# A change to a kernel

A Trainium2 kernel in raw Bass. Each change is traced through the code before it is run; then its result is given, and at the end why.

## The inputs

From the reference program:

~~~python
kernel_name = 'mk_xattn_ffn_d2_seqx_r4_d37f6e'
~~~

The reference program's inputs, by name, type and shape:

~~~text
x: float32 [8, 512, 256]
ctx_1024: float32 [8, 512, 256]
L0_xattn_ig_kernel: float32 [768, 4]
L0_xattn_ig_bias: float32 [4]
L0_xattn_fg_kernel: float32 [768, 4]
L0_xattn_fg_bias: float32 [4]
L0_xattn_outnorm_weight: float32 [4, 64]
L0_ffn_w1: float32 [256, 1024]
L0_ffn_b1: float32 [1024]
L0_ffn_w2: float32 [1024, 256]
L0_ffn_b2: float32 [256]
L1_xattn_W_Query: float32 [256, 1024]
L1_xattn_W_Key: float32 [256, 1024]
L1_xattn_W_Value: float32 [256, 1024]
L1_xattn_W_Output: float32 [1024, 256]
L1_xattn_B_Query: float32 [1024]
L1_xattn_B_Key: float32 [1024]
L1_xattn_B_Value: float32 [1024]
L1_xattn_B_Output: float32 [256]
L1_ffn_gate_w: float32 [8, 256]
L1_ffn_w1: float32 [8, 256, 256]
L1_ffn_w2: float32 [8, 256, 256]
~~~

## The kernel

This version passes the check below. Parts that the changes do not touch are left out, as marked.

~~~python
from contextlib import ExitStack
import concourse.bass as bass
from concourse import mybir
F32 = mybir.dt.float32
BF16 = mybir.dt.bfloat16
I32 = mybir.dt.int32
U32 = mybir.dt.uint32
ALU = mybir.AluOpType
ACT = mybir.ActivationFunctionType
AX = mybir.AxisListType
ds = bass.ds
P = 128
B, S, D = 8, 512, 256
N = B * S
TPB = S // P
NT = N // P
DC = D // P
MH, MD = 4, 64
F = 1024
FC = F // P
AH, AD = 16, 64
HP = AH // 2
E, EF = 8, 256
CAP = N // E
CT = CAP // P
ROW = D + E
SPARE = P
# ... lines 28 to 30 left out
def sems(ctx, nc, phase, names):
    return {n: ctx.enter_context(nc.semaphore(f"{phase}_{n}")) for n in names.split()}
def wait_apart(eng, sem, value):
    eng.wait_ge(sem, value)
    eng.nop(nofuse=True)
def norm_batch_dve(dve, s, i, x_all, tmp, wait_free):
    for t in range(TPB):
        ins = dve.bn_stats(tmp["stats"][:, t, :], x_all[:, ds(i * TPB + t, 1), :].rearrange("p a d -> p (a d)"))
    ins.then_inc(s["stats"], 1)
    wait_apart(dve, s["stats"], i + 1)
    for t in range(TPB):
        ins = dve.bn_aggr(tmp["mv"][:, t, :], tmp["stats"][:, t, :])
    ins.then_inc(s["mv"], 1)
    dve.wait_ge(s["mv"], i + 1)
    dve.tensor_scalar(tmp["ve"][:, :], tmp["mv"][:, :, 1], LN_EPS, None, ALU.add).then_inc(s["ve"], 1)
    wait_free()
    dve.wait_ge(s["rstd"], i + 1)
    for t in range(TPB):
        ins = dve.tensor_scalar(tmp["xn"][:, t, :], x_all[:, ds(i * TPB + t, 1), :].rearrange("p a d -> p (a d)"),
                                tmp["mv"][:, t, 0:1], tmp["rstd"][:, t:t + 1], ALU.subtract, ALU.mult)
    ins.then_inc(s["xn"], 1)
def norm_batch_pool(pool, s, i, tmp, minus_half):
    wait_apart(pool, s["ve"], i + 1)
    pool.tensor_tensor(tmp["rstd"][:, :], tmp["ve"][:, :], minus_half[:, 0:TPB], ALU.pow).then_inc(s["rstd"], 1)
def norm_tmp(sb, count):
    return [{"stats": sb(f"stats{n}", [P, TPB, 6], F32), "mv": sb(f"mv{n}", [P, TPB, 2], F32),
             "ve": sb(f"ve{n}", [P, TPB], F32), "rstd": sb(f"rstd{n}", [P, TPB], F32),
             "xn": sb(f"xn{n}", [P, TPB, D], F32)} for n in range(count)]
def allocator(ctx, nc, phase):
# ... lines 60 to 75 stand in the diff
                pool.memset(c["sel"][:, :, :], 0.0)
                pool.memset(c["lower"][:, :], 1.0)
                pool.memset(c["ones_row"][:, :], 1.0)
                pool.memset(c["ones_bf"][:, :], 1.0)
                pool.memset(c["minus_half"][:, :], -0.5)
                pool.memset(c["earlier"][:, :, :], 1.0).then_inc(s["zero"], 1)
                pool.wait_ge(s["zero"], 1)
# ... lines 83 to 88 left out
                pool.affine_select(out=c["earlier"][:, :, :], in_=c["earlier"][:, :, :], compare_op=ALU.is_gt,
                                   fill=0.0, base=0, pattern=[[1, E], [-1, E]], channel_multiplier=0)
                pool.iota(c["slot"][:, :], pattern=[[1, P]], base=0, channel_multiplier=0,
                          allow_small_or_imprecise_dtypes=True)
                pool.iota(c["part"][:, :], pattern=[[0, 1]], base=0, channel_multiplier=1,
                          allow_small_or_imprecise_dtypes=True)
# ... lines 95 to 101 stand in the diff
    with ExitStack() as ctx:
        sb = allocator(ctx, nc, "mg")
        tmp = norm_tmp(sb, 2)
        ctx_s = sb("ctx", [P, 2, TPB, D], F32)
        gk_in = sb("gk_in", [P, 3 * DC, 2 * MH], F32)
        gate_w = sb("gate_w", [P, 2 * DC, GW], F32)
        gbias = sb("gbias", [GW, 1], F32)
        own = sb("own", [GW, B, S], F32)
        ig, fg, absf, efg, lfg, cums, g, gmax, logmax, floor = (
            sb(n, [R, S], F32) for n in "ig fg absf efg lfg cums g gmax logmax floor".split())
        ps = ctx.enter_context(nc.psum_tensor("mg_ps", [P, 8, 512], F32))
        XN_BANK, CTX_BANK, GATE_BANK, COL_BANK = 0, 2, 4, 6
        s = sems(ctx, nc, "mg", "w bias wset gw ctx0 ctx1 stats mv ve rstd xn xn_turned ctx_turned xnT ctxT gates own own_stored "
                 "ig_in fg_in rows act_rows cols_ps cols max_stored")
        cv = ctx_in.rearrange("b (t p) d -> b p t d", p=P)
        ident = c["ident"]
        BANKS_FREE = 2
        with nc.Block() as block:
            @block.sync
            def _(sp):
# ... lines 122 to 124 left out
                def store_gates(i):
                    sp.wait_ge(s["own"], BANKS_FREE + i + 1)
# ... lines 127 to 152 left out
            def _(pool):
                pool.memset(gbias[:, :], 0.0).then_inc(s["wset"], 1)
                with pool.Fori(0, B // 2) as pair:
                    for par in range(2):
                        norm_batch_pool(pool, s, pair * 2 + par, tmp[par], c["minus_half"])
# ... lines 158 to 201 left out
            def _(act):
                def keep_turned(i):
                    act.wait_ge(s["xn_turned"], i + 1)
                    for k in range(DC):
                        ins = act.copy(xnT_all[:, k, ds(i * S, S)], ps[:, XN_BANK + k, :])
                    ins.then_inc(s["xnT"], 1)
                    act.wait_ge(s["ctx_turned"], i + 1)
                    for k in range(DC):
                        ins = act.copy(ctxT_all[:, k, ds(i * S, S)], ps[:, CTX_BANK + k, :])
                    ins.then_inc(s["ctxT"], 1)
# ... lines 212 to 224 left out
                act.wait_ge(s["rows"], 1)
# ... lines 226 to 228 left out
                act.wait_ge(s["rows"], 6)
                act.activation(floor[:, :], logmax[:, :], ACT.Exp, scale=-1.0).then_inc(s["act_rows"], 1)
            @block.vector
            def _(dve):
                dve.sem_inc(s["own"], BANKS_FREE)
                dve.memset(gate_w[:, :, :], 0.0).then_inc(s["gw"], 1)
                dve.wait_ge(s["gw"], 1)
                dve.wait_ge(s["w"], 16 * 2)
                for half in range(2):
                    src = gk_in[:, :, MH * half:MH * half + MH]
                    dst = gate_w[:, :, 32 * half:32 * half + MH]
# ... lines 240 to 246 stand in the diff
                        i = pair * 2 + par
                        norm_batch_dve(dve, s, i, x_all, tmp[par], lambda: dve.wait_ge(s["xn_turned"], i - 1))
                def row(ins, k):
                    ins.then_inc(s["rows"], 1)
                    dve.wait_ge(s["rows"], k)
# ... lines 252 to 258 left out
                row(dve.tensor_tensor_scan(cums[:, :], c["ones_row"][0:R, :], fg[:, :], 0.0, ALU.mult, ALU.add), 3)
# ... lines 260 to 263 left out
                dve.tensor_copy(cols[:, :, :, :], ps[:, COL_BANK, 0:2 * TPB * R].rearrange(
                    "p (a t r) -> p a t r", a=2, t=TPB)).then_inc(s["cols"], 1)
def mlstm_mix(nc, c, x_all, xnT_all, ctxT_all, cols, max_rows, ctx_in, outnorm):
    OFF = [0, 512, 896, 1152]
    LEN = [S - P * t for t in range(TPB)]
    PACK = sum(LEN)
    U = MH * B
    with ExitStack() as ctx:
        sb = allocator(ctx, nc, "mm")
# ... lines 273 to 284 left out
        ps = ctx.enter_context(nc.psum_tensor("mm_ps", [P, 8, 512], F32))
        M_BANK, C_BANK, H_BANK, TURN_BANK = 0, 2, 5, 7
# ... lines 287 to 309 left out
        with nc.Block() as block:
# ... lines 311 to 403 left out
                    pool.tensor_tensor(nrm[:, 7, :], nrm[:, 6, :], c["minus_half"][:, 0:MH * TPB],
                                       ALU.pow).then_inc(s["fin_pow"], 1)
# ... lines 406 to 425 left out
            def _(dve):
                def weigh(u, i, par, h):
                    dve.wait_ge(s["d_masked"], TPB * (u + 1))
                    wait_count(dve, s["pv"], u - 1)
                    for bank in range(3):
                        dve.wait_ge(s["c_ps"], u * 3 + bank + 1)
                        lo, n = OFF[bank], (LEN[bank] if bank < 2 else LEN[2] + LEN[3])
# ... lines 433 to 464 left out
                def slot(i, par, h):
                    for k, stage in ((-2, keep_head), (0, weigh)):
                        at = unit_at(i, par, h, k)
                        if at:
                            stage(*at)
# ... lines 470 to 523 stand in the diff
        tmp_in, tmp_out = norm_tmp(sb, 2)
        w1_s = sb("w1", [P, DC, F], F32)
        w2_s = sb("w2", [P, FC, D], F32)
# ... lines 527 to 529 left out
        ps = ctx.enter_context(nc.psum_tensor("mlp_ps", [P, 8, 512], F32))
        H_BANK, Y_BANK, TURN_BANK = 0, 4, 6
        YB = TPB // 2
        s = sems(ctx, nc, "mlp", "w h_ps hT y_ps y b")
        s_in = sems(ctx, nc, "mli", "stats mv ve rstd xn turned out")
        s_out = sems(ctx, nc, "mlo", "stats mv ve rstd xn turned out")
        FREE_AT_START = [s["y"], s["y_ps"], s_in["turned"], s_out["turned"], s_out["out"]]
        def every_row(eng, step):
            step(0, first=True)
            with eng.Fori(1, B - 1) as i:
                step(i)
            step(B - 1, last=True)
        with nc.Block() as block:
            @block.sync
            def _(sp):
                sp.dma_start(w1_s[:, :, :], w1.rearrange("(c p) f -> p c f", p=P)).then_inc(s["w"], 16)
                sp.dma_start(w2_s[:, :, :], w2.rearrange("(c p) d -> p c d", p=P)).then_inc(s["w"], 16)
                sp.dma_start(b1_s[:, :], b1.rearrange("(c p) -> p c", p=P), allow_slow_non_contiguous=True).then_inc(s["w"], 16)
                sp.dma_start(b2_s[:, :], b2.rearrange("(a d) -> a d", a=1).broadcast_to([P, D])).then_inc(s["w"], 16)
            @block.gpsimd
            def _(pool):
                def step(i, first=False, last=False):
                    if not last:
                        norm_batch_pool(pool, s_in, i + 1, tmp_in, c["minus_half"])
                    norm_batch_pool(pool, s_out, i, tmp_out, c["minus_half"])
                norm_batch_pool(pool, s_in, 0, tmp_in, c["minus_half"])
                every_row(pool, step)
            @block.tensor
            def _(pe):
                def turn(sn, i, tmp):
                    pe.wait_ge(sn["xn"], i + 1)
                    for k in range(DC):
                        for t in range(TPB):
                            ins = pe.transpose(ps[:, TURN_BANK + k, P * t:P * t + P], tmp["xn"][:, t, P * k:P * k + P],
                                               c["ident"][:, :])
                    ins.then_inc(sn["turned"], 1)
                def step(i, first=False, last=False):
# ... lines 567 to 596 left out
                def keep_turned(sn, i):
                    act.wait_ge(sn["turned"], i + 2)
                    for k in range(DC):
                        ins = act.copy(xnT_all[:, k, ds(i * S, S)], ps[:, TURN_BANK + k, :])
                    ins.then_inc(sn["out"], 1)
                def step(i, first=False, last=False):
                    act.wait_ge(s["y_ps"], YB * i + 1)
                    for f in range(FC):
                        act.wait_ge(s["h_ps"], FC * i + f + 1)
                        act.activation(hT[:, f, :], ps[:, H_BANK + f % 4, :], ACT.Gelu, bias=b1_s[:, f:f + 1]
                                       ).then_inc(s["hT"], 1)
                    if not last:
                        keep_turned(s_in, i + 1)
                    if not first:
                        keep_turned(s_out, i - 1)
# ... lines 612 to 638 left out
def attention(nc, c, x_all, xnT_all, ctxT_all, Wq, Wk, Wv, Wo, Bq, Bk, Bv, Bo):
# ... lines 640 to 642 left out
    with ExitStack() as ctx:
        sb = allocator(ctx, nc, "at")
# ... lines 645 to 661 left out
        ps = ctx.enter_context(nc.psum_tensor("at_ps", [P, 8, 512], F32))
        S_BANK, T_BANK, A_BANK, O_BANK, Y_BANK = 0, 2, 4, 6, 7
# ... lines 664 to 672 left out
        def every_unit(eng, body, begin_pair=None):
# ... lines 674 to 691 left out
        with nc.Block() as block:
# ... lines 693 to 751 left out
                def turn(u, j, first=False):
                    pe.wait_ge(s["pn"], NBL * u + j + 1)
                    if j >= 2:
                        wait_turned_copies(pe, u, j - 1)
                    elif not first:
                        wait_turned_copies(pe, u - 1, NBL - 1 + j)
                    for t in range(TPB):
                        ins = pe.transpose(ps[:, T_BANK + j % 2, P * t:P * t + P], Pr[:, j % 4, P * t:P * t + P],
                                           c["ident"][:, :])
                    ins.then_inc(s["t_ps"], 1)
# ... lines 762 to 848 left out
            def _(pool):
                def body(u, par, first=False, last=False, switch=None, drain=False):
                    if drain:
                        return
                    for j in range(NBL):
                        wait_apart(pool, s["rinv"], NBL * u + j + 1)
                        pool.tensor_scalar(Pr[:, j % 4, :], Pr[:, j % 4, :], rinv[:, j % 4:j % 4 + 1], 1.0,
                                           ALU.mult, ALU.mult).then_inc(s["pn"], 1)
                every_unit(pool, body)
            @block.vector
            def _(dve):
# ... lines 860 to 889 left out
                def add_out(u, half):
                    dve.wait_ge(s["y_ps"], 2 * u + half + 1)
                    xv = x_all[:, ds((u % B) * TPB + 2 * half, 2), :].rearrange("p t d -> p (t d)")
# ... lines 893 to 931 left out
                every_unit(dve, body)
                dve.wait_ge(s["x"], 2 * U)
# ... lines 934 to 960 stand in the diff
        pos = sb("pos", [P, NT, E], F32)
        need = sb("need", [P, E], F32)
# ... lines 963 to 966 left out
        rhs = sb("rhs", [P, 2, NT, 3, CT], BF16)
        got = sb("got", [P, 3, CT], F32)
# ... lines 969 to 975 stand in the diff
        def over_e(a):
            return a.rearrange("p (t a) -> p t a", a=1).broadcast_to([P, NT, E])
# ... lines 978 to 1025 stand in the diff
                                        stop=t == NT - 1)
# ... lines 1027 to 1048 stand in the diff
                v(dve.tensor_reduce(red[:, 1, :], lg[:, :, :], AX.X, ALU.add))
                v(dve.reciprocal(red[:, 2, :], red[:, 1, :]))
# ... lines 1051 to 1084 stand in the diff
                    v(dve.tensor_copy(tot[:, :, :], ps[:, 3, 0:NE].rearrange("p (t e) -> p e t", e=E)))
                    for e in range(E):
                        ins = dve.tensor_tensor_scan(offs[:, e, 1:NT + 1], c["ones_row"][:, 0:NT], tot[:, e, :], 0.0,
                                                     ALU.mult, ALU.add)
                    v(ins)
# ... lines 1090 to 1096 stand in the diff
                v(dve.tensor_tensor(t1[:, :, :], t1[:, :, :], pos[:, :, :], ALU.mult))
                v(dve.tensor_tensor(t1[:, :, :], t1[:, :, :], t2[:, :, :], ALU.add))
                v(dve.tensor_tensor(final[:, :, :], t1[:, :, :], sel[:, :, :], ALU.mult))
                dve.tensor_copy(flat(mask_b), flat(final)).then_inc(s["built"], 1)
# ... lines 1101 to 1110 left out
                v(dve.tensor_scalar(c["spare"][:, :], c["part"][:, :], float(N), None, ALU.add))
                def build(e):
# ... lines 1113 to 1119 left out
                                        c["tile_no"][:, :].rearrange("p (t a) -> p t a", a=1).broadcast_to([P, NT, CT]),
                                        ALU.mult))
                    v(dve.tensor_scalar(rhs[:, e % 2, :, 1, :], is_chunk[:, :, :], c["part"][:, 0:1], None, ALU.mult))
                    dve.tensor_copy(rhs[:, e % 2, :, 2, :], is_chunk[:, :, :]).then_inc(s["built"], 1)
                def read(e):
                    dve.wait_ge(s["slot_ps"], e + 1)
# ... lines 1126 to 1131 left out
                    v(dve.scalar_tensor_tensor(out=idx_put[:, e, :], in0=away[:, :], scalar=c["spare"][:, 0:1],
                                               in1=tok[:, :], op0=ALU.mult, op1=ALU.add))
                for e in range(E + 1):
                    if e < E:
# ... lines 1136 to 1142 stand in the diff
        w1_in = sb("w1_in", [P, 2, EC, D], F32)
        w2_in = sb("w2_in", [P, 2, DC, EF], F32)
# ... lines 1145 to 1149 left out
        xT = sb("xT", [P, 2, DC, CAP], F32)
        hT = sb("hT", [P, EC, CAP], F32)
        y = sb("y", [P, 2, CT, D], F32)
        ps = ctx.enter_context(nc.psum_tensor("ex_ps", [P, 8, 512], F32))
        W_BANK, X_BANK, H_BANK, Y_BANK = 0, 2, 4, 6
        s = sems(ctx, nc, "ex", "w0 w1 ix ix_put got0 got1 w_ps wT x_ps xT sc h_ps hT y_ps y put landed")
# ... lines 1156 to 1161 left out
        def is_first(e):
            return isinstance(e, int) and e == 0
        def is_last(e):
            return isinstance(e, int) and e == E - 1
        with nc.Block() as block:
# ... lines 1167 to 1181 left out
            def _(pool):
# ... lines 1183 to 1194 left out
                def step(e, par):
# ... lines 1196 to 1199 left out
                    pool.sem_inc(s["landed"], 1)
# ... lines 1201 to 1204 left out
                    for t in range(CT):
                        pool.indirect_dma_start(
# ... lines 1207 to 1212 stand in the diff
            def _(pe):
                def turn_weights(e, par):
# ... lines 1215 to 1227 left out
                def turn_tokens(e, par):
                    pe.wait_ge(s[f"got{par}"], 16 * CT * (e // 2 + 1))
                    if not is_first(e):
                        pe.wait_ge(s["xT"], e)
# ... lines 1232 to 1236 left out
                def step(e, par):
# ... lines 1238 to 1261 left out
            def _(act):
                def keep_tokens(e, par):
                    act.wait_ge(s["x_ps"], e + 1)
                    for k in range(DC):
                        ins = act.copy(xT[:, par, k, :], ps[:, X_BANK + k, :])
                    ins.then_inc(s["xT"], 1)
                def step(e, par):
                    if not is_first(e):
                        act.wait_ge(s["y_ps"], e)
                    for f in range(EC):
                        act.wait_ge(s["h_ps"], EC * e + f + 1)
                        act.activation(hT[:, f, :], ps[:, H_BANK + f, :], ACT.Gelu).then_inc(s["hT"], 1)
                    if not is_last(e):
                        keep_tokens(e + 1, 1 - par)
                keep_tokens(0, 0)
                every_expert(act, step)
            @block.vector
            def _(dve):
# ... lines 1280 to 1286 left out
                def step(e, par):
# ... lines 1288 to 1299 left out
                    for t in range(CT):
                        ins = dve.tensor_scalar(y[:, par, t, :],
                                                ps[:, Y_BANK + t // 2, D * (t % 2):D * (t % 2) + D],
                                                sc[:, t:t + 1], None, ALU.mult)
# ... lines 1304 to 1325 stand in the diff
        s = sems(ctx, nc, "fi", "y0 y1 sum out")
        yv = ysum[0:N, :].rearrange("(t p) d -> p t d", p=P)
        ov = out.rearrange("b (t p) d -> p (b t) d", p=P)
        with nc.Block() as block:
            @block.sync
            def _(sp):
                for i in range(B):
                    if i >= 2:
                        sp.wait_ge(s["sum"], i - 1)
                    sp.dma_start(y[:, i % 2, :, :], yv[:, i * TPB:(i + 1) * TPB, :]).then_inc(s[f"y{i % 2}"], 16)
            @block.vector
            def _(dve):
                for i in range(B):
                    dve.wait_ge(s[f"y{i % 2}"], 16 * (i // 2 + 1))
                    xv = x_all[:, i * TPB:(i + 1) * TPB, :]
                    dve.tensor_tensor(xv, xv, y[:, i % 2, :, :], ALU.add).then_inc(s["sum"], 1)
            @block.scalar
            def _(act):
                for i in range(B):
                    act.wait_ge(s["sum"], i + 1)
                    act.dma_start(ov[:, i * TPB:(i + 1) * TPB, :], x_all[:, i * TPB:(i + 1) * TPB, :]).then_inc(s["out"], 16)
                act.wait_ge(s["out"], 16 * B)
def build(nc, a, rows, ysum, gate_rows, max_rows, out):
    with ExitStack() as ctx:
        sb = allocator(ctx, nc, "k")
        x_all = sb("x", [P, NT, D], F32)
        c = {"ident": sb("ident", [P, P], F32), "sel": sb("sel", [MH, MH, P], F32), "lower": sb("lower", [P, P], F32),
# ... lines 1353 to 1371 stand in the diff
                          a["L0_xattn_outnorm_weight"])
            mlp(nc, c, x_all, xnT_all, a["L0_ffn_w1"], a["L0_ffn_b1"], a["L0_ffn_w2"], a["L0_ffn_b2"])
# ... lines 1374 to 1390 stand in the diff
        "L1_xattn_W_Key", "L1_xattn_W_Value", "L1_xattn_W_Output", "L1_xattn_B_Query", "L1_xattn_B_Key",
        "L1_xattn_B_Value", "L1_xattn_B_Output", "L1_ffn_gate_w", "L1_ffn_w1", "L1_ffn_w2"]
def kernel(**inputs):
# ... lines 1394 to 1402 left out
    rows = nc.dram_tensor("rows", (N, ROW), F32, kind="Internal").ap()
    ysum = nc.dram_tensor("ysum", (N + SPARE, D), F32, kind="Internal").ap()
    out = nc.dram_tensor("out_0", (B, S, D), F32, kind="ExternalOutput").ap()
    gate_rows = nc.dram_tensor("gate_rows", (2, B, MH, S), F32, kind="Internal").ap()
    max_rows = nc.dram_tensor("max_rows", (B, MH, S), F32, kind="Internal").ap()
# ... lines 1408 to 1410 left out
~~~

## The check

Each version is built for the chip and then run in the instruction-level simulator with its race detector on. The run must end, and the outputs must be finite and agree with the reference within bounds. A version can fail by a data race, a semaphore race, a deadlock, NaN or inf, wrong values, a read of memory that it has not written, or a refusal by the build. The simulator fills memory that was never written with NaN and refuses most reads of bytes that still belong to an earlier tile.

## Change 1, to the kernel above

~~~diff
--- before.py
+++ after.py
@@ -60,16 +60,34 @@
     def sb(name, shape, dt):
         return ctx.enter_context(nc.sbuf_tensor(f"{phase}_{name}", shape, dt))
     return sb
-def setup(nc, c, x, x_all):
+def setup(nc, c, long, x, x_all, ysum):
     with ExitStack() as ctx:
-        s = sems(ctx, nc, "st", "x zero fill")
+        s = sems(ctx, nc, "st", "zeros zero fill lower")
         with nc.Block() as block:
             @block.sync
             def _(sp):
                 xv = x.rearrange("b (t p) d -> p (b t) d", p=P)
-                for i in range(B):
-                    sp.dma_start(x_all[:, i * TPB:(i + 1) * TPB, :], xv[:, i * TPB:(i + 1) * TPB, :]).then_inc(s["x"], 16)
-                sp.wait_ge(s["x"], 16 * B)
+                sp.dma_start(x_all[:, 0:TPB, :], xv[:, 0:TPB, :]).then_inc(long["x_first"], 16)
+            @block.scalar
+            def _(act):
+                xv = x.rearrange("b (t p) d -> p (b t) d", p=P)
+                for i in range(1, B):
+                    act.dma_start(x_all[:, i * TPB:(i + 1) * TPB, :], xv[:, i * TPB:(i + 1) * TPB, :]
+                                  ).then_inc(long["x_rest"], 16)
+                act.wait_ge(s["zeros"], 1)
+                for part in range((N + SPARE) // P // E + 1):
+                    rows_left = min(E * P, N + SPARE - part * E * P)
+                    act.dma_start(ysum[part * E * P:part * E * P + rows_left, :].rearrange("(t p) d -> p t d", p=P),
+                                  c["zeros"][:, 0:rows_left // P, :]).then_inc(long["cleared"], 16)
+            @block.vector
+            def _(dve):
+                dve.memset(c["zeros"][:, :, :], 0.0).then_inc(s["zeros"], 1)
+                dve.memset(c["group"][:, :], 0.0).then_inc(s["zeros"], 1)
+                dve.wait_ge(s["zeros"], 2)
+                for g in range(P // NT):
+                    dve.memset(c["group"][NT * g:NT * g + NT, NT * g:NT * g + NT], 1.0)
+                dve.wait_ge(s["fill"], 1)
+                dve.tensor_copy(c["lower_bf"][:, :], c["lower"][:, :]).then_inc(s["lower"], 1)
             @block.gpsimd
             def _(pool):
                 pool.memset(c["ident"][:, :], 0.0)
@@ -95,7 +113,7 @@
                 pool.iota(c["tile_no"][:, :], pattern=[[1, NT]], base=0, channel_multiplier=0,
                           allow_small_or_imprecise_dtypes=True).then_inc(s["fill"], 1)
                 pool.wait_ge(s["fill"], 1)
-def mlstm_gates(nc, c, x_all, xnT_all, ctxT_all, cols, gate_rows, max_rows, ctx_in, ig_kernel, ig_bias, fg_kernel,
+def mlstm_gates(nc, c, long, x_all, xnT_all, ctxT_all, cols, gate_rows, max_rows, ctx_in, ig_kernel, ig_bias, fg_kernel,
                 fg_bias):
     R = MH * B
     GW = 36
@@ -240,7 +258,9 @@
                     dve.tensor_copy(dst[:, 0:DC, :], src[:, 0:DC, :]).then_inc(s["gw"], 1)
                     dve.tensor_tensor(dst[:, DC:2 * DC, :], src[:, DC:2 * DC, :], src[:, 2 * DC:3 * DC, :],
                                       ALU.add).then_inc(s["gw"], 1)
+                dve.wait_ge(long["x_first"], 16)
                 norm_batch_dve(dve, s, 0, x_all, tmp[0], lambda: None)
+                dve.wait_ge(long["x_rest"], 16 * (B - 1))
                 norm_batch_dve(dve, s, 1, x_all, tmp[1], lambda: None)
                 with dve.Fori(1, B // 2) as pair:
                     for par in range(2):
@@ -470,54 +490,6 @@
                     if h and not (isinstance(i, int) and i == 0):
                         finish_heads(i - 1, 1 - par, h - 1)
                 every_slot(dve, slot)
-def norm_and_turn(nc, c, phase, x_all, xnT_all, rows=None):
-    with ExitStack() as ctx:
-        sb = allocator(ctx, nc, phase)
-        tmp = norm_tmp(sb, 1)[0]
-        ps = ctx.enter_context(nc.psum_tensor(f"{phase}_ps", [P, DC, 512], F32))
-        s = sems(ctx, nc, phase, "stats mv ve rstd xn turned out stored")
-        FREE_AT_START = "turned stored out".split()
-        with nc.Block() as block:
-            @block.gpsimd
-            def _(pool):
-                with pool.Fori(0, B) as i:
-                    norm_batch_pool(pool, s, i, tmp, c["minus_half"])
-            @block.vector
-            def _(dve):
-                for name in FREE_AT_START:
-                    dve.sem_inc(s[name], 1)
-                with dve.Fori(0, B) as i:
-                    def wait_free():
-                        dve.wait_ge(s["turned"], i + 1)
-                        if rows is not None:
-                            dve.wait_ge(s["stored"], 16 * i + 1)
-                    norm_batch_dve(dve, s, i, x_all, tmp, wait_free)
-            @block.tensor
-            def _(pe):
-                with pe.Fori(0, B) as i:
-                    pe.wait_ge(s["xn"], i + 1)
-                    pe.wait_ge(s["out"], i + 1)
-                    for k in range(DC):
-                        for t in range(TPB):
-                            ins = pe.transpose(ps[:, k, P * t:P * t + P], tmp["xn"][:, t, P * k:P * k + P],
-                                               c["ident"][:, :])
-                    ins.then_inc(s["turned"], 1)
-            @block.scalar
-            def _(act):
-                with act.Fori(0, B) as i:
-                    act.wait_ge(s["turned"], i + 2)
-                    for k in range(DC):
-                        ins = act.copy(xnT_all[:, k, ds(i * S, S)], ps[:, k, :])
-                    ins.then_inc(s["out"], 1)
-            if rows is not None:
-                @block.sync
-                def _(sp):
-                    rv = rows.rearrange("(b t p) d -> b p t d", p=P, t=TPB)
-                    with sp.Fori(0, B) as i:
-                        sp.wait_ge(s["xn"], i + 1)
-                        sp.dma_start(rv[ds(i, 1), :, :, 0:D].rearrange("a p t d -> p (a t) d"),
-                                     tmp["xn"][:, :, :]).then_inc(s["stored"], 16)
-                    sp.wait_ge(s["stored"], 16 * B + 1)
 def mlp(nc, c, x_all, xnT_all, w1, b1, w2, b2):
     with ExitStack() as ctx:
         sb = allocator(ctx, nc, "mlp")
@@ -934,27 +906,134 @@
                 with dve.Fori(0, NT) as t:
                     xv = x_all[:, ds(t, 1), :].rearrange("p a d -> p (a d)")
                     dve.tensor_tensor(xv, xv, bo_s[:, :], ALU.add).then_inc(s["bo_add"], 1)
-def router(nc, c, xnT_all, gate_w, rows, prob, final, idx_get, idx_put, valid):
+def logits(nc, c, x_all, gate_w, rows, lg):
+    with ExitStack() as ctx:
+        sb = allocator(ctx, nc, "lo")
+        tmp = norm_tmp(sb, 2)
+        gw = sb("gw", [E, D], F32)
+        gT = sb("gT", [P, DC, E], F32)
+        xT = sb("xT", [P, 2, DC, S], F32)
+        ps = ctx.enter_context(nc.psum_tensor("lo_ps", [P, 8, 512], F32))
+        TURN_BANK, L_BANK, G_BANK = 0, 4, 6
+        s = sems(ctx, nc, "lo", "gw gT_ps gT stats mv ve rstd xn turned xT l_ps lg stored0 stored1")
+        def every_row(step):
+            def looped(eng):
+                step(0, 0)
+                with eng.Fori(0, B // 2 - 1) as pair:
+                    step(pair * 2 + 1, 1)
+                    step(pair * 2 + 2, 0)
+                step(B - 1, 1)
+            return looped
+        def is_first(i):
+            return isinstance(i, int) and i == 0
+        with nc.Block() as block:
+            @block.sync
+            def _(sp):
+                rv = rows.rearrange("(b t p) d -> b p t d", p=P, t=TPB)
+                def step(i, par):
+                    sp.wait_ge(s["xn"], i + 1)
+                    sp.dma_start(rv[ds(i, 1), :, :, 0:D].rearrange("a p t d -> p (a t) d"),
+                                 tmp[par]["xn"][:, :, :]).then_inc(s[f"stored{par}"], 16)
+                sp.dma_start(gw[:, :], gate_w).then_inc(s["gw"], 16)
+                every_row(step)(sp)
+                sp.wait_ge(s["stored0"], 16 * B // 2)
+                sp.wait_ge(s["stored1"], 16 * B // 2)
+            @block.gpsimd
+            def _(pool):
+                every_row(lambda i, par: norm_batch_pool(pool, s, i, tmp[par], c["minus_half"]))(pool)
+            @block.vector
+            def _(dve):
+                def step(i, par):
+                    def wait_free():
+                        if not is_first(i) and not (isinstance(i, int) and i == 1):
+                            dve.wait_ge(s["turned"], i - 1)
+                            dve.wait_ge(s[f"stored{par}"], 16 * (i // 2))
+                    norm_batch_dve(dve, s, i, x_all, tmp[par], wait_free)
+                dve.wait_ge(s["gT_ps"], 1)
+                dve.tensor_copy(gT[:, :, :], ps[:, G_BANK, 0:DC * E].rearrange("p (k e) -> p k e", k=DC)
+                                ).then_inc(s["gT"], 1)
+                step(0, 0)
+                step(1, 1)
+                with dve.Fori(1, B // 2) as pair:
+                    step(pair * 2, 0)
+                    step(pair * 2 + 1, 1)
+            @block.tensor
+            def _(pe):
+                def turn(i, par):
+                    pe.wait_ge(s["xn"], i + 1)
+                    for k in range(DC):
+                        for t in range(TPB):
+                            ins = pe.transpose(ps[:, TURN_BANK + DC * par + k, P * t:P * t + P],
+                                               tmp[par]["xn"][:, t, P * k:P * k + P], c["ident"][:, :])
+                    ins.then_inc(s["turned"], 1)
+                def map_gates(i, par):
+                    pe.wait_ge(s["xT"], i + 1)
+                    if not (isinstance(i, int) and i < 2):
+                        pe.wait_ge(s["lg"], i - 1)
+                    for t in range(TPB):
+                        for k in range(DC):
+                            ins = pe.matmul(ps[:, L_BANK + par, E * t:E * t + E], xT[:, par, k, P * t:P * t + P],
+                                            gT[:, k, :], start=k == 0, stop=k == DC - 1)
+                    ins.then_inc(s["l_ps"], 1)
+                pe.wait_ge(s["gw"], 16)
+                for k in range(DC):
+                    ins = pe.transpose(ps[:, G_BANK, E * k:E * k + E], gw[:, P * k:P * k + P], c["ident"][0:E, 0:E])
+                ins.then_inc(s["gT_ps"], 1)
+                pe.wait_ge(s["gT"], 1)
+                turn(0, 0)
+                turn(1, 1)
+                map_gates(0, 0)
+                turn(2, 0)
+                map_gates(1, 1)
+                with pe.Fori(1, B // 2 - 1) as pair:
+                    turn(pair * 2 + 1, 1)
+                    map_gates(pair * 2, 0)
+                    turn(pair * 2 + 2, 0)
+                    map_gates(pair * 2 + 1, 1)
+                turn(B - 1, 1)
+                map_gates(B - 2, 0)
+                map_gates(B - 1, 1)
+            @block.scalar
+            def _(act):
+                def keep_turned(i, par):
+                    act.wait_ge(s["turned"], i + 1)
+                    for k in range(DC):
+                        ins = act.copy(xT[:, par, k, :], ps[:, TURN_BANK + DC * par + k, :])
+                    ins.then_inc(s["xT"], 1)
+                def keep_logits(i, par):
+                    act.wait_ge(s["l_ps"], i + 1)
+                    act.copy(lg[:, ds(i * TPB, TPB), :],
+                             ps[:, L_BANK + par, 0:TPB * E].rearrange("p (t e) -> p t e", e=E)).then_inc(s["lg"], 1)
+                keep_turned(0, 0)
+                with act.Fori(0, B // 2 - 1) as pair:
+                    keep_turned(pair * 2 + 1, 1)
+                    keep_logits(pair * 2, 0)
+                    keep_turned(pair * 2 + 2, 0)
+                    keep_logits(pair * 2 + 1, 1)
+                keep_turned(B - 1, 1)
+                keep_logits(B - 2, 0)
+                keep_logits(B - 1, 1)
+def router(nc, c, lg, rows, prob, final, idx_get, idx_put, valid):
     with ExitStack() as ctx:
         sb = allocator(ctx, nc, "ro")
-        gw = sb("gw", [E, D], F32)
-        gT = sb("gT", [P, DC, E], F32)
-        lT = sb("lT", [E, S], F32)
-        lg = sb("lg", [P, NT, E], F32)
         red = sb("red", [P, 3, NT], F32)
         pair_a = sb("pair_a", [P, NT, E, E], F32)
-        pair_b = sb("pair_b", [P, NT, E, E], F32)
         before = sb("before", [P, NT, E], F32)
         rank = sb("rank", [P, NT, E], F32)
         sel = sb("sel", [P, NT, E], F32)
-        key = sb("key", [P, NT, E], F32)
+        key_e = sb("key", [P, E, NT], F32)
+        key_rows = sb("key_rows", [P, 2, P], F32)
+        below = sb("below", [P, P], F32)
+        T2 = sb("T2", [P, 2], F32)
+        cand = sb("cand", [P, 2], F32)
+        step = sb("step", [P, 2], F32)
+        cnt2 = sb("cnt2", [P, 2], F32)
+        T_diag = sb("T_diag", [P, E], F32)
         t1 = sb("t1", [P, NT, E], F32)
         t2 = sb("t2", [P, NT, E], F32)
         cnt = sb("cnt", [P, E], F32)
         cnt_b = sb("cnt_b", [P, E], BF16)
         T = sb("T", [P, E], F32)
-        cand = sb("cand", [P, E], F32)
-        step = sb("step", [P, E], F32)
         mask_b = sb("mask_b", [P, NT, E], BF16)
         tot = sb("tot", [P, E, NT], F32)
         offs = sb("offs", [P, E, NT + 1], F32)
@@ -969,7 +1048,9 @@
         tok = sb("tok", [P, CT], F32)
         away = sb("away", [P, CT], F32)
         ps = ctx.enter_context(nc.psum_tensor("ro_ps", [P, 4, 512], F32))
-        s = sems(ctx, nc, "ro", "gw gT_ps gT l_ps lT lt_ps lg v ones_mm pre_mm prob exp slot_ps built")
+        s = sems(ctx, nc, "ro", "stored v key key_ps count found T_ps ones_mm pre_mm prob exp slot_ps built")
+        key = key_e[:, :, :].rearrange("p e t -> p t e")
+        HALF = E // 2
         NE = NT * E
         def flat(a):
             return a[:, :, :].rearrange("p t e -> p (t e)")
@@ -978,48 +1059,41 @@
         def over_t(a):
             return a.rearrange("p (a e) -> p a e", a=1).broadcast_to([P, NT, E])
         STEPS = list(range(2, -25, -1))
-        FREE_AT_START = "lT lg".split()
         with nc.Block() as block:
             @block.sync
             def _(sp):
-                sp.dma_start(gw[:, :], gate_w).then_inc(s["gw"], 16)
                 sp.wait_ge(s["prob"], 1)
                 with nc.allow_non_contiguous_dma("8 probabilities per row"):
-                    sp.dma_start(rows.rearrange("(t p) d -> p t d", p=P)[:, :, D:ROW], prob[:, :, :]).then_inc(s["gw"], 16)
-                sp.wait_ge(s["gw"], 32)
+                    sp.dma_start(rows.rearrange("(t p) d -> p t d", p=P)[:, :, D:ROW], prob[:, :, :]).then_inc(s["stored"], 16)
+                sp.wait_ge(s["stored"], 16)
             @block.scalar
             def _(act):
                 act.wait_ge(s["v"], 2)
                 act.activation(flat(lg), flat(lg), ACT.Exp).then_inc(s["exp"], 1)
             @block.tensor
             def _(pe):
-                pe.wait_ge(s["gw"], 16)
-                for k in range(DC):
-                    ins = pe.transpose(ps[:, 0, E * k:E * k + E], gw[:, P * k:P * k + P], c["ident"][0:E, 0:E])
-                ins.then_inc(s["gT_ps"], 1)
-                pe.wait_ge(s["gT"], 1)
-                with pe.Fori(0, B) as i:
-                    pe.wait_ge(s["lT"], i + 1)
-                    for k in range(DC):
-                        ins = pe.matmul(ps[0:E, 1, :], gT[:, k, :], xnT_all[:, k, ds(i * S, S)], start=k == 0,
-                                        stop=k == DC - 1)
-                    ins.then_inc(s["l_ps"], 1)
-                    pe.wait_ge(s["lT"], i + 2)
-                    wait_apart(pe, s["lg"], i + 1)
-                    for t in range(TPB):
-                        ins = pe.transpose(ps[:, 2, t * E:t * E + E], lT[:, P * t:P * t + P],
-                                           c["ident"][0:E, 0:E])
-                    ins.then_inc(s["lt_ps"], 1)
-                for n in range(len(STEPS) + 1):
-                    pe.wait_ge(s["built"], n + 1)
-                    pe.matmul(ps[:, 0, 0:E], c["ones_bf"][:, :], cnt_b[:, :], start=True, stop=True).then_inc(s["ones_mm"], 1)
+                pe.wait_ge(s["key"], 1)
+                for half in range(2):
+                    ins = pe.transpose(ps[:, 2, P * half:P * half + P],
+                                       key_e[:, HALF * half:HALF * half + HALF, :].rearrange("p e t -> p (e t)"),
+                                       c["ident"][:, :])
+                ins.then_inc(s["key_ps"], 1)
+                for n in range(len(STEPS)):
+                    pe.wait_ge(s["count"], n + 1)
+                    pe.matmul(ps[:, 0, 0:2], c["group"][:, :], cnt2[:, :], start=True, stop=True
+                              ).then_inc(s["found"], 1)
+                pe.wait_ge(s["count"], len(STEPS) + 1)
+                pe.matmul(ps[:, 2, 0:E], c["ones_row"][:, 0:P], T_diag[:, :], start=True, stop=True
+                          ).then_inc(s["T_ps"], 1)
+                pe.wait_ge(s["built"], 1)
+                pe.matmul(ps[:, 0, 0:E], c["ones_bf"][:, :], cnt_b[:, :], start=True, stop=True).then_inc(s["ones_mm"], 1)
                 for n in range(2):
-                    pe.wait_ge(s["built"], len(STEPS) + 2 + n)
+                    pe.wait_ge(s["built"], 2 + n)
                     pe.matmul(ps[:, 1, 0:NE], c["lower_bf"][:, :], flat(mask_b), start=True, stop=True)
                     pe.matmul(ps[:, 3, 0:NE], c["ones_bf"][:, :], flat(mask_b), start=True, stop=True
                               ).then_inc(s["pre_mm"], 1)
                 for e in range(E):
-                    pe.wait_ge(s["built"], len(STEPS) + 4 + e)
+                    pe.wait_ge(s["built"], 4 + e)
                     for t in range(NT):
                         ins = pe.matmul(ps[:, e % 2, 0:3 * CT], onehot[:, e % 2, t, :],
                                         rhs[:, e % 2, t, :, :].rearrange("p a c -> p (a c)"), start=t == 0,
@@ -1027,22 +1101,11 @@
                     ins.then_inc(s["slot_ps"], 1)
             @block.vector
             def _(dve):
-                for name in FREE_AT_START:
-                    dve.sem_inc(s[name], 1)
                 n = [0]
                 def v(ins):
                     n[0] += 1
                     ins.then_inc(s["v"], 1)
                     dve.wait_ge(s["v"], n[0])
-                dve.wait_ge(s["gT_ps"], 1)
-                dve.tensor_copy(gT[:, :, :], ps[:, 0, 0:DC * E].rearrange("p (k e) -> p k e", k=DC)).then_inc(s["gT"], 1)
-                with dve.Fori(0, B) as i:
-                    dve.wait_ge(s["l_ps"], i + 1)
-                    dve.tensor_copy(lT[:, :], ps[0:E, 1, :]).then_inc(s["lT"], 1)
-                    dve.wait_ge(s["lt_ps"], i + 1)
-                    dve.tensor_copy(lg[:, ds(i * TPB, TPB), :],
-                                    ps[:, 2, 0:TPB * E].rearrange("p (t e) -> p t e", e=E)).then_inc(s["lg"], 1)
-                dve.wait_ge(s["lg"], B + 1)
                 v(dve.tensor_reduce(red[:, 0, :], lg[:, :, :], AX.X, ALU.max))
                 v(dve.tensor_tensor(lg[:, :, :], lg[:, :, :], over_e(red[:, 0, :]), ALU.subtract))
                 dve.wait_ge(s["exp"], 1)
@@ -1051,34 +1114,49 @@
                 dve.tensor_tensor(prob[:, :, :], lg[:, :, :], over_e(red[:, 2, :]), ALU.mult).then_inc(s["prob"], 1)
                 dve.wait_ge(s["prob"], 1)
                 pj = prob[:, :, :].rearrange("p t (a e) -> p t a e", a=1).broadcast_to([P, NT, E, E])
-                pe_ = prob[:, :, :].rearrange("p t (e a) -> p t e a", a=1).broadcast_to([P, NT, E, E])
-                tie = c["earlier"][:, :, :].rearrange("p (a e) j -> p a e j", a=1).broadcast_to([P, NT, E, E])
-                v(dve.tensor_tensor(pair_a[:, :, :, :], pj, pe_, ALU.is_equal))
-                v(dve.tensor_tensor(pair_a[:, :, :, :], pair_a[:, :, :, :], tie, ALU.mult))
-                v(dve.tensor_tensor(pair_b[:, :, :, :], pj, pe_, ALU.is_gt))
-                v(dve.tensor_tensor(pair_a[:, :, :, :], pair_a[:, :, :, :], pair_b[:, :, :, :], ALU.add))
+                for e in range(E):
+                    own = prob[:, :, e:e + 1]
+                    if e:
+                        dve.tensor_tensor(pair_a[:, :, e, 0:e], prob[:, :, 0:e], own.broadcast_to([P, NT, e]), ALU.is_ge)
+                    if e < E - 1:
+                        ins = dve.tensor_tensor(pair_a[:, :, e, e + 1:E], prob[:, :, e + 1:E],
+                                                own.broadcast_to([P, NT, E - 1 - e]), ALU.is_gt)
+                    dve.memset(pair_a[:, :, e, e:e + 1], 0.0)
+                v(dve.memset(T2[:, :], 0.0))
                 v(dve.tensor_reduce(rank[:, :, :], pair_a[:, :, :, :], AX.X, ALU.add))
                 v(dve.tensor_tensor(pair_a[:, :, :, :], pair_a[:, :, :, :], pj, ALU.mult))
                 v(dve.tensor_reduce(before[:, :, :], pair_a[:, :, :, :], AX.X, ALU.add))
                 v(dve.tensor_scalar(flat(sel), flat(before), 0.9, None, ALU.is_lt))
                 v(dve.tensor_scalar(flat(rank), flat(rank), 1.0, None, ALU.add))
-                v(dve.tensor_tensor(key[:, :, :], rank[:, :, :], prob[:, :, :], ALU.subtract))
-                v(dve.tensor_tensor(key[:, :, :], key[:, :, :], sel[:, :, :], ALU.mult))
+                v(dve.tensor_tensor(key, rank[:, :, :], prob[:, :, :], ALU.subtract))
+                v(dve.tensor_tensor(key, key, sel[:, :, :], ALU.mult))
                 v(dve.tensor_scalar(flat(t1), flat(sel), -FAR, FAR, ALU.mult, ALU.add))
-                v(dve.tensor_tensor(key[:, :, :], key[:, :, :], t1[:, :, :], ALU.add))
-                v(dve.memset(T[:, :], 0.0))
+                dve.tensor_tensor(key, key, t1[:, :, :], ALU.add).then_inc(s["key"], 1)
+                dve.wait_ge(s["key"], 1)
                 def count(which):
-                    v(dve.tensor_tensor(t2[:, :, :], key[:, :, :], over_t(which), ALU.is_lt))
+                    v(dve.tensor_tensor(t2[:, :, :], key, over_t(which), ALU.is_lt))
                     v(dve.tensor_reduce(cnt[:, :], t2[:, :, :].rearrange("p t e -> p e t"), AX.X, ALU.add))
                     dve.tensor_copy(cnt_b[:, :], cnt[:, :]).then_inc(s["built"], 1)
+                dve.wait_ge(s["key_ps"], 1)
+                v(dve.tensor_copy(key_rows[:, :, :], ps[:, 2, 0:2 * P].rearrange("p (a q) -> p a q", a=2)))
                 for k, bit in enumerate(STEPS):
-                    v(dve.tensor_scalar(cand[:, :], T[:, :], 2.0 ** bit, None, ALU.add))
-                    count(cand[:, :])
-                    dve.wait_ge(s["ones_mm"], k + 1)
-                    v(dve.tensor_scalar(step[:, :], ps[:, 0, 0:E], float(CAP), 2.0 ** bit, ALU.is_lt, ALU.mult))
-                    v(dve.tensor_tensor(T[:, :], T[:, :], step[:, :], ALU.add))
+                    v(dve.tensor_scalar(cand[:, :], T2[:, :], 2.0 ** bit, None, ALU.add))
+                    for half in range(2):
+                        ins = dve.tensor_scalar(below[:, :], key_rows[:, half, :], cand[:, half:half + 1], 0.0,
+                                                ALU.is_lt, ALU.add, accum_out=cnt2[:, half:half + 1])
+                    ins.then_inc(s["count"], 1)
+                    dve.wait_ge(s["found"], k + 1)
+                    v(dve.tensor_scalar(step[:, :], ps[:, 0, 0:2], float(CAP), 2.0 ** bit, ALU.is_lt, ALU.mult))
+                    v(dve.tensor_tensor(T2[:, :], T2[:, :], step[:, :], ALU.add))
+                one = c["ident"][:, :].rearrange("p (g r) -> p g r", r=NT)[:, :, 0]
+                for half in range(2):
+                    ins = dve.tensor_scalar(T_diag[:, HALF * half:HALF * half + HALF], one, T2[:, half:half + 1], None,
+                                            ALU.mult)
+                ins.then_inc(s["count"], 1)
+                dve.wait_ge(s["T_ps"], 1)
+                v(dve.tensor_copy(T[:, :], ps[:, 2, 0:E]))
                 count(T[:, :])
-                dve.wait_ge(s["ones_mm"], len(STEPS) + 1)
+                dve.wait_ge(s["ones_mm"], 1)
                 v(dve.tensor_scalar(need[:, :], ps[:, 0, 0:E], -1.0, float(CAP), ALU.mult, ALU.add))
                 def ranks(k):
                     dve.wait_ge(s["pre_mm"], k + 1)
@@ -1090,7 +1168,7 @@
                     v(dve.tensor_tensor(pos[:, :, :], ps[:, 1, 0:NE].rearrange("p (t e) -> p t e", e=E),
                                         offs[:, :, 0:NT].rearrange("p e t -> p t e"), ALU.add))
                 v(dve.memset(offs[:, :, :], 0.0))
-                v(dve.tensor_tensor(t1[:, :, :], key[:, :, :], over_t(T[:, :]), ALU.is_equal))
+                v(dve.tensor_tensor(t1[:, :, :], key, over_t(T[:, :]), ALU.is_equal))
                 dve.tensor_copy(flat(mask_b), flat(t1)).then_inc(s["built"], 1)
                 ranks(0)
                 v(dve.tensor_tensor(pos[:, :, :], pos[:, :, :], over_t(need[:, :]), ALU.is_lt))
@@ -1136,7 +1214,7 @@
                         build(e)
                     if e:
                         read(e - 1)
-def experts(nc, c, rows, ysum, w1, w2, idx_get, idx_put, valid):
+def experts(nc, c, long, rows, ysum, w1, w2, idx_get, idx_put, valid):
     EC = EF // P
     with ExitStack() as ctx:
         sb = allocator(ctx, nc, "ex")
@@ -1207,6 +1285,7 @@
                             out=ysum, out_offset=bass.IndirectOffsetOnAxis(ap=ix[:, par, 1, t:t + 1], axis=0),
                             in_=y[:, par, t, :], in_offset=None, compute_op=ALU.add).then_inc(s["put"], 16)
                 gather(0, 0)
+                pool.wait_ge(long["cleared"], 16 * ((N + SPARE) // P // E + 1))
                 every_expert(pool, step)
                 pool.wait_ge(s["put"], 16 * CT * E)
             @block.tensor
@@ -1304,22 +1383,6 @@
                     ins.then_inc(s["y"], 1)
                 keep_weights(0, 0)
                 every_expert(dve, step)
-def clear_sum(nc, ysum):
-    with ExitStack() as ctx:
-        z = ctx.enter_context(nc.sbuf_tensor("cl_z", [P, D], F32))
-        s = sems(ctx, nc, "cl", "z out")
-        R = (N + SPARE) // P
-        with nc.Block() as block:
-            @block.vector
-            def _(dve):
-                dve.memset(z[:, :], 0.0).then_inc(s["z"], 1)
-            @block.sync
-            def _(sp):
-                sp.wait_ge(s["z"], 1)
-                yv = ysum.rearrange("(t p) d -> t p d", p=P)
-                for t in range(R):
-                    sp.dma_start(yv[t], z[:, :]).then_inc(s["out"], 16)
-                sp.wait_ge(s["out"], 16 * R)
 def finish(nc, x_all, ysum, out):
     with ExitStack() as ctx:
         y = ctx.enter_context(nc.sbuf_tensor("fi_y", [P, 2, TPB, D], F32))
@@ -1353,19 +1416,17 @@
              "lower_bf": sb("lower_bf", [P, P], BF16), "ones_row": sb("ones_row", [P, S], F32),
              "ones_bf": sb("ones_bf", [P, P], BF16), "minus_half": sb("minus_half", [P, 16], F32),
              "earlier": sb("earlier", [P, E, E], F32), "slot": sb("slot", [P, P], F32), "part": sb("part", [P, 1], F32),
-             "tile_no": sb("tile_no", [P, NT], F32), "spare": sb("spare", [P, 1], F32)}
-        setup(nc, c, a["x"], x_all)
-        with nc.Block() as block:
-            @block.vector
-            def _(dve):
-                dve.tensor_copy(c["lower_bf"][:, :], c["lower"][:, :])
+             "tile_no": sb("tile_no", [P, NT], F32), "spare": sb("spare", [P, 1], F32), "group": sb("group", [P, P], F32),
+             "zeros": sb("zeros", [P, E, D], F32)}
+        long = sems(ctx, nc, "k", "x_first x_rest cleared")
+        setup(nc, c, long, a["x"], x_all, ysum)
         with ExitStack() as mid:
             sbm = allocator(mid, nc, "m")
             ctxT_all = sbm("ctxT", [P, DC, N], F32)
             xnT_all = sbm("xnT", [P, DC, N], F32)
             with ExitStack() as mix:
                 cols = allocator(mix, nc, "mx")("cols", [P, 2, TPB, MH * B], F32)
-                mlstm_gates(nc, c, x_all, xnT_all, ctxT_all, cols, gate_rows, max_rows, a["ctx_1024"],
+                mlstm_gates(nc, c, long, x_all, xnT_all, ctxT_all, cols, gate_rows, max_rows, a["ctx_1024"],
                             a["L0_xattn_ig_kernel"], a["L0_xattn_ig_bias"], a["L0_xattn_fg_kernel"],
                             a["L0_xattn_fg_bias"])
                 mlstm_mix(nc, c, x_all, xnT_all, ctxT_all, cols, max_rows, a["ctx_1024"],
@@ -1374,17 +1435,16 @@
             attention(nc, c, x_all, xnT_all, ctxT_all, a["L1_xattn_W_Query"], a["L1_xattn_W_Key"],
                       a["L1_xattn_W_Value"], a["L1_xattn_W_Output"], a["L1_xattn_B_Query"], a["L1_xattn_B_Key"],
                       a["L1_xattn_B_Value"], a["L1_xattn_B_Output"])
-        clear_sum(nc, ysum)
         prob = sb("prob", [P, NT, E], F32)
         final = sb("final", [P, NT, E], F32)
         idx_get = sb("idx_get", [P, E, CT], I32)
         idx_put = sb("idx_put", [P, E, CT], I32)
         valid = sb("valid", [P, E, CT], F32)
         with ExitStack() as mid:
-            xnT_all = allocator(mid, nc, "r")("xnT", [P, DC, N], F32)
-            norm_and_turn(nc, c, "n3", x_all, xnT_all, rows)
-            router(nc, c, xnT_all, a["L1_ffn_gate_w"], rows, prob, final, idx_get, idx_put, valid)
-        experts(nc, c, rows, ysum, a["L1_ffn_w1"], a["L1_ffn_w2"], idx_get, idx_put, valid)
+            lg = allocator(mid, nc, "r")("lg", [P, NT, E], F32)
+            logits(nc, c, x_all, a["L1_ffn_gate_w"], rows, lg)
+            router(nc, c, lg, rows, prob, final, idx_get, idx_put, valid)
+        experts(nc, c, long, rows, ysum, a["L1_ffn_w1"], a["L1_ffn_w2"], idx_get, idx_put, valid)
         finish(nc, x_all, ysum, out)
 _INS = ["x", "ctx_1024", "L0_xattn_ig_kernel", "L0_xattn_ig_bias", "L0_xattn_fg_kernel", "L0_xattn_fg_bias",
         "L0_xattn_outnorm_weight", "L0_ffn_w1", "L0_ffn_b1", "L0_ffn_w2", "L0_ffn_b2", "L1_xattn_W_Query",
~~~

### Trace

1. Inventory, in diff order.
- `setup`: x loads split over SP (`x_first`) and ACT (`x_rest`); `ysum` clearing moves here (`cleared`); DVE fills `zeros`, `group` and `lower_bf`.
- `mlstm_gates`: two added DVE waits on `long`.
- `norm_and_turn` goes. New `logits`: two `tmp` sets, `gw`, `gT`, `xT`, PSUM banks 0-6, semaphores "lo".
- `router`: loses the logits; threshold search on transposed keys (`key_e`, `key_rows`, `T2`, `cnt2`, `T_diag`), PSUM banks 0-3, semaphores `key key_ps count found T_ps`, renumbered `built`.
- `experts`: wait on `cleared`. `clear_sum` goes. `build`: new arguments and persistent tensors.

2. Does the clearing cover `ysum`? N + SPARE is 4224, so the loop count is 33 // 8 + 1 = 5. Parts 0 to 3 take 1024 rows (8 slices of `zeros`), and part 4 starts at 4096 with `rows_left` 128 and one slice. All 4224 rows are written. The five increments give 80, and Pool waits for `16 * 5` = 80 before `every_expert`. The earlier `gather(0, 0)` reads `rows`, not `ysum`. The full total is awaited, so the sharing of one semaphore by several DMAs does no harm.

3. `act.wait_ge(s["zeros"], 1)`: could the `group` memset meet it? Both increments come from DVE in order, `zeros` first, so value 1 means that `zeros` is filled. DVE then waits for 2 before writing the ones into `group`. Those memsets start at partitions 0, 32, 64 and 96. `lower_bf` is copied after `fill` reaches 1, which the last Pool iota posts after the `lower` work. Lines 83 to 88 are left out; no other printed increment touches `fill`.

4. Who awaits x? ACT sends rows 1 to 7, so `x_rest` totals 112. DVE waits `x_first` 16 before batch 0 and `16 * (B - 1)` = 112 before batch 1. Batches from 2 follow on DVE. Later phases come after this block ends. The semaphores live in `build`'s stack, so an in-flight DMA does not outlive them.

5. Space: persistent growth is 8192 + 512 bytes per partition. The gates phase adds up to about 165 KiB with both transposed arrays. The mix and attention totals cannot be formed from the printed lines.

6. `logits`, DVE and SP. Rows alternate `par`. At i = 2, DVE waits `turned` ≥ 1 and `stored0` ≥ 16; at i = 3, `turned` ≥ 2 and `stored1` ≥ 16; at i = 7, `turned` ≥ 6 and `stored1` ≥ 48. Each is exactly the release of row i - 2. Row 2's store follows `xn` 3, which follows `stored0` 16, so only one DMA per semaphore is in flight. SP visits 0, then 1 to 6 in three trips, then 7; each `stored` ends at 64 = `16 * B // 2`.

7. `logits`, PE: order t0 t1 m0 t2 m1, trips t3 m2 t4 m3 and t5 m4 t6 m5, then t7 m6 m7. Can t2 overwrite banks 0-1 before ACT has read row 0? m0 waited `xT` ≥ 1, which is that copy. t3 follows m1 (`xT` ≥ 2), and t7 follows m5 (`xT` ≥ 6). Bank 4 at m2 waits `lg` ≥ 1; m7 waits `lg` ≥ 6, the copy of row 5 from bank 5.
Is `xT` overwritten too early by ACT? kt2 waits `turned` ≥ 3, and t2 stands after m0 on PE. The Trainium skill's TensorE page says that matmuls complete in program order, so m0 has read it.

8. Deadlock in `logits`? ACT runs kt0, then kt1 kl0 kt2 kl1, kt3 kl2 kt4 kl3, kt5 kl4 kt6 kl5, kt7 kl6 kl7. kl0 needs m0, needing kt0. m2 needs kt2 and kl0. m3 needs kt3 and kl1. m7 needs kt7 and kl5. Every need lies earlier on ACT. The `gw` load is issued before any SP wait, and `gT` is exchanged once. No cycle.

9. The matmul groups for four t share a bank, each with `start=k == 0`. Does a later start spoil an earlier sum? The groups run one after another, and the skill's PSUM page says that a start clears bits, not data. Output [128 tokens, 8] matches `lg[:, 4i:4i+4, :]`.

10. `pair_a`. For j < e the test is `is_ge`, for j > e `is_gt`, and the diagonal is 0; the old code had equality times `earlier` (j < e) plus greater, which is the same. The writes are disjoint, 64 entries per t. All precede `v(dve.memset(T2...))`, whose wait covers them by DVE order before the reduce reads.

11. Search. Transposed row q = 32*e_local + t holds that expert's keys over 128 partitions. The two transposes fill bank 2, columns 0-255, and the copy waits `key_ps`. `accum_out` gives the count per row, where `ALU.add` with 0.0 sums whichever way the second op is read. `group` sums 32 rows, so each partition gets its expert's count, at most 4096 and exact. `count` 1 meets `found` 1, `count` 27 meets `found` 27; DVE rewrites `cnt2` only after `found`, and PE rewrites bank 0 only after the next `count`, which follows the DVE read.

12. `below` is written by half 0 and again by half 1 with no wait between. Race? Nothing reads it. The DVE is strict FIFO and the next op does not start until the pipe is empty; the skill's VectorE warning concerns a read after a write. The two writes keep their order, though whether the detector counts an unwaited overwrite on one engine is not settled by this code. This remains a small risk.

13. Threshold broadcast. `one` picks ident[p, 32g], so `T_diag[p, 4*half + g]` is T2[32g, half] at p = 32g and zero elsewhere. The ones matmul copies it to all partitions. `count` reaches 28 = `len(STEPS) + 1`. Bank 2 was read long before. `T` keeps its value under multiplication by one, which matters for the later `is_equal`.

14. `built` numbering: `count(T)` gives 1, the masks give 2 and 3, and build(e) gives 4 + e. PE waits for 1, `2 + n` and `4 + e`. `ones_mm` is awaited at 1. The removed waits on `gT`, `lT` and `lg` went together with their producers.

15. Weighing. Counts, banks and ranges close. The riskiest new access is the accumulate into `ysum` that was cleared at the start, closed by `pool.wait_ge(long["cleared"], ...)` at 80. The residual doubts are the repeated write of `below` and the unseen space totals. The forecast is a pass.

Verdict before the run: it passes the check (chance of passing: 77 in 100).

### Result

The version failed with a data race.

~~~text
RaceCondition: Single-core race (core 0)
WRITE(ro_below) without proper synchronization with prior op WRITE(ro_below) which is DVE instruction #2596, but this WRITE is only synchronized with DVE instructions through #2595.
Prior Instruction I-7035 : DVE TensorScalarPtr wait:S[ro_v]>=15 out=[dt.float32@ro_below_set:[[128, 128], [1, 128]], dt.float32@ro_cnt2_set:[[2, 128], [1, 1]]] in=[dt.float32@ro_key_rows_set:[[256, 128], [1, 128]], dt.float32@ro_cand_set:[[2, 128], [1, 1]], 0] op0=AluOpType.is_lt reverse0=False op1=AluOpType.add reverse1=False apply_transpose=False is_tensor_scalar_addr=False is_scalar_tensor_tensor=False is_tensor_tensor_scan=False negate_second_output=False 
Current Instruction I-7036 : DVE TensorScalarPtr out=[dt.float32@ro_below_set:[[128, 128], [1, 128]], dt.float32@ro_cnt2_set+1:[[2, 128], [1, 1]]] in=[dt.float32@ro_key_rows_set+128:[[256, 128], [1, 128]], dt.float32@ro_cand_set+1:[[2, 128], [1, 1]], 0] op0=AluOpType.is_lt reverse0=False op1=AluOpType.add reverse1=False apply_transpose=False is_tensor_scalar_addr=False is_scalar_tensor_tensor=False is_tensor_tensor_scan=False negate_second_output=False  update:S[ro_count]++1
  Fil
~~~

## Trying a fix

Step 12 found this: instruction I-7036 (half 1) rewrites `ro_below` after I-7035 (half 0), DVE #2596, while synchronized only through #2595. A repair needs separate destinations, a wait or an explicit drain; separate destinations remove the overlap. `T_diag` and `cnt2` already use separate columns.

~~~diff
--- before.py
+++ after.py
@@ -1024,5 +1024,5 @@
         key_e = sb("key", [P, E, NT], F32)
         key_rows = sb("key_rows", [P, 2, P], F32)
-        below = sb("below", [P, P], F32)
+        below = sb("below", [P, 2, P], F32)
         T2 = sb("T2", [P, 2], F32)
         cand = sb("cand", [P, 2], F32)
@@ -1143,5 +1143,5 @@
                     v(dve.tensor_scalar(cand[:, :], T2[:, :], 2.0 ** bit, None, ALU.add))
                     for half in range(2):
-                        ins = dve.tensor_scalar(below[:, :], key_rows[:, half, :], cand[:, half:half + 1], 0.0,
+                        ins = dve.tensor_scalar(below[:, half, :], key_rows[:, half, :], cand[:, half:half + 1], 0.0,
                                                 ALU.is_lt, ALU.add, accum_out=cnt2[:, half:half + 1])
                     ins.then_inc(s["count"], 1)
~~~

The halves now write disjoint ranges. The next search step reuses them only after `found`, which PE posts after `count`, which half 1 posts behind half 0, so the reuse is ordered too. The cost is 512 bytes per partition, against 8192 freed by `pair_b`. The code after the search has not been reached by the run; a hidden race or a wrong `accum_out` meaning is the remaining risk. A pass is likely. Chance of passing: 85 in 100.

The patched version passed the check.

The pass confirms that separate destinations remove the reported overlap and that no second fault lay behind it for this check; it was not run on a chip. The patch cures the reported fault: each half has its own bytes, and no wait is added. As nothing reads `below`, the patch changes no wanted value; it removes the repeated write that the checker reports. It gives up 512 bytes per partition. The printed code shows no other place to mend.

## Why change 1 failed

The deciding rule comes from the message: a repeated DVE write to the same bytes needs synchronization with the earlier write, and DVE's program order does not count. Before the change, the search wrote its comparison once per step, into `t2`, through `v(...)`, which waits on DVE's own semaphore before the next instruction.

A chip should not be harmed. `below` is scratch that no printed line reads, so the order of its writes cannot change the result; the wanted values go to separate columns of `cnt2`. The Trainium skill's TensorE page calls the VectorE queue strict FIFO, and the hazard measured on its VectorE page is a read after a write. Here the checker asks for more than that measured hazard would. No run on a chip is shown (not run).

The trace in hindsight. Step 12 reached the exact pair and then let chip behaviour answer a question about the race detector. It took strict FIFO order and an unread buffer as grounds to call the overwrite "a small risk". Step 15 then named the accumulate into `ysum`, which a wait covers, as the riskiest new access, and forecast a pass.

The printed code pointed the other way. The helper `v` waits after each instruction, and unwaited DVE runs elsewhere in the change write disjoint bytes: step 10 found this for `pair_a`, and the two `T_diag` writes use separate column halves. The `below` pair is the one that overlaps, and the patched version passed once that overlap was gone. Step 12 also said flatly that the next op does not start until the pipe is empty, but the VectorE page adds that a next op that is not held starts earlier, so the flush was no proof of order either.

To carry over. When DVE is given several instructions with no wait between them, in a loop or not, compare all their outputs, including the discarded main output beside an `accum_out`. Bytes that DVE writes twice, with no wait or drain between that covers the first write, are a race for this checker, even if nothing reads them. This does not carry over to the matmuls of one accumulation group: those in `logits` write the same PSUM bytes with no wait between them, and the patched version passed.
